# Layer-norm statistics pipelined one pair deeper: squares moved to the scalar engine, in-place centring on Pool, and a new schedule for all five engines

A Trainium2 kernel in raw Bass, reviewed for correctness before it was run.

## The reference

~~~python
import numpy as np
import jax
import jax.numpy as jnp
def _softmax(x, axis=-1):
    return jax.nn.softmax(x, axis=axis)
def _gelu(x):
    return jax.nn.gelu(x, approximate=True)
def _silu(x):
    return jax.nn.silu(x)
def _sigmoid(x):
    return jax.nn.sigmoid(x)
def _layernorm(x, axis=-1, eps=1e-05):
    m = jnp.mean(x, axis=axis, keepdims=True)
    v = jnp.var(x, axis=axis, keepdims=True)
    return (x - m) / jnp.sqrt(v + eps)
def _scatter_add(tgt, idx, src, axis=0):
    return tgt.at[idx].add(src)
def _segment_sum(src, seg, n):
    return jax.ops.segment_sum(src, seg, n)
kernel_name = 'mk_xattn_seq_d1_seqx_r8_237627'
def setup_inputs(seed: int=0):
    np.random.seed(seed)
    _w = jnp.asarray
    def _rec_inputs():
        import jax
        import jax.numpy as jnp
        _rk = jax.random.key(seed)
        x = -0.0002928 + 1 * jax.random.normal(jax.random.fold_in(_rk, 1), (64, 64, 256), jnp.float32)
        _lenS = 64 - jax.random.randint(jax.random.fold_in(_rk, 7), (64,), 0, max(1, 64 // 4) + 1, jnp.int32)
        _lenS2 = 64 - jax.random.randint(jax.random.fold_in(_rk, 8), (64,), 0, max(1, 64 // 4) + 1, jnp.int32)
        _ctx_2048P = jax.random.normal(jax.random.fold_in(_rk, 11), (64, 16, 256), jnp.float32)
        _ctx_2048c = jax.random.dirichlet(jax.random.fold_in(_rk, 511), 0.3 * jnp.ones((16,), jnp.float32), (64, 64))
        _ctx_2048t = jnp.einsum('bsk,bkd->bsd', _ctx_2048c, _ctx_2048P)
        _ctx_2048t = _ctx_2048t * jax.lax.rsqrt(jnp.mean(jnp.square(_ctx_2048t)) + 1e-12) * 0.953939
        ctx_2048 = -1.39393e-06 + 0.999914 * (_ctx_2048t + 0.3 * jax.random.normal(jax.random.fold_in(_rk, 611), (64, 64, 256), jnp.float32))
        return (x, ctx_2048)
    x, ctx_2048 = _rec_inputs()
    def _L0_xattn_setup():
        import jax, jax.numpy as jnp
        import numpy as np
        N, C, S, S2, H, CTX = (4, 64, 256, 256, 8, 64)
        EPS = 1e-05
        key = jax.random.key(seed)
        ks = jax.random.split(key, 6)
        sd = lambda fan: 1.0 / np.sqrt(fan)
        return {'input': jax.random.normal(ks[0], (N, C, S), jnp.float32), 'context': jax.random.normal(ks[1], (N, CTX, S2), jnp.float32), 'gamma': jnp.ones((C,), jnp.float32), 'beta': jnp.zeros((C,), jnp.float32), 'Wq': jax.random.normal(ks[2], (C * H, C), jnp.float32) * sd(C), 'bq': jnp.zeros((C * H,), jnp.float32), 'Wkv': jax.random.normal(ks[3], (C * H * 2, CTX), jnp.float32) * sd(CTX), 'bkv': jnp.zeros((C * H * 2,), jnp.float32), 'Wo': jax.random.normal(ks[4], (C, C * H), jnp.float32) * sd(C * H), 'bo': jnp.zeros((C,), jnp.float32)}
    _L0_xattn_all = _L0_xattn_setup()
    _L0_xattn_in = {k: v for k, v in _L0_xattn_all.items() if k in ('gamma', 'beta', 'Wq', 'bq', 'Wkv', 'bkv', 'Wo', 'bo')}
    del _L0_xattn_all
    return {'x': x, 'ctx_2048': ctx_2048, 'L0_xattn_gamma': _L0_xattn_in['gamma'], 'L0_xattn_beta': _L0_xattn_in['beta'], 'L0_xattn_Wq': _L0_xattn_in['Wq'], 'L0_xattn_bq': _L0_xattn_in['bq'], 'L0_xattn_Wkv': _L0_xattn_in['Wkv'], 'L0_xattn_bkv': _L0_xattn_in['bkv'], 'L0_xattn_Wo': _L0_xattn_in['Wo'], 'L0_xattn_bo': _L0_xattn_in['bo']}
def reference(x, ctx_2048, L0_xattn_gamma, L0_xattn_beta, L0_xattn_Wq, L0_xattn_bq, L0_xattn_Wkv, L0_xattn_bkv, L0_xattn_Wo, L0_xattn_bo):
    import jax
    import jax.numpy as jnp
    def _L0_xattn_ref(input, context, gamma, beta, Wq, bq, Wkv, bkv, Wo, bo):
        import jax, jax.numpy as jnp
        import numpy as np
        N, C, S, S2, H, CTX = (4, 64, 256, 256, 8, 64)
        EPS = 1e-05
        n, c, s = input.shape
        h = H
        mu = jnp.mean(input, axis=(1, 2), keepdims=True)
        var = jnp.var(input, axis=(1, 2), keepdims=True)
        xn = (input - mu) * jax.lax.rsqrt(var + EPS)
        xn = xn * gamma[None, :, None] + beta[None, :, None]
        q = jnp.einsum('oc,ncs->nos', Wq, xn) + bq[None, :, None]
        kv = jnp.einsum('od,nds->nos', Wkv, context) + bkv[None, :, None]
        q = q.reshape(n, h, c, s).transpose(0, 1, 3, 2)
        kv = kv.reshape(n, 2 * h, c, -1).transpose(0, 1, 3, 2)
        k, v = (kv[:, :h], kv[:, h:])
        scale = c ** (-0.25)
        att = jax.nn.softmax(jnp.einsum('nhqc,nhkc->nhqk', q * scale, k * scale), axis=-1)
        y = jnp.einsum('nhqk,nhkc->nhqc', att, v)
        y = y.transpose(0, 1, 3, 2).reshape(n, h * c, s)
        out = jnp.einsum('co,nos->ncs', Wo, y) + bo[None, :, None]
        return input + out
    x = _L0_xattn_ref(x, ctx_2048, L0_xattn_gamma, L0_xattn_beta, L0_xattn_Wq, L0_xattn_bq, L0_xattn_Wkv, L0_xattn_bkv, L0_xattn_Wo, L0_xattn_bo)
    return x
_drawn_inputs = setup_inputs
def setup_inputs(seed=0):
    import zlib
    import numpy as np
    out = dict(_drawn_inputs(seed))
    spreads = {'L0_xattn_gamma': (1.0, 0.2),
     'L0_xattn_beta': (0.0, 0.1),
     'L0_xattn_bq': (0.0, 0.1),
     'L0_xattn_bkv': (0.0, 0.1),
     'L0_xattn_bo': (0.0, 0.1)}
    factors = {}
    for name, (base, spread) in spreads.items():
        noise = np.random.default_rng([zlib.crc32(name.encode()), seed]).standard_normal(out[name].shape)
        drawn = base * np.exp(spread * noise) if base else spread * noise
        out[name] = jnp.asarray(drawn.astype(out[name].dtype))
    for name, factor in factors.items():
        out[name] = (out[name] * factor).astype(out[name].dtype)
    return out
~~~

## The kernel before

This version passed the check below.

~~~python
from contextlib import ExitStack
import concourse.bass as bass
from concourse import mybir
F32 = mybir.dt.float32
ALU = mybir.AluOpType
ACT = mybir.ActivationFunctionType
AX = mybir.AxisListType
B, C, S = 64, 64, 256
K, CK = 256, 64
H = 8
EPS = 1e-5
SCALE = float(C) ** -0.5
PS = 2
NPAIR = B // PS
UNITS = PS * H
STEPS = UNITS // 2
QT = S // 128
HP = H // 2
KB = K // 32
QB = 4
PAIRS_OF_BANKS = 2
SLOTS = 4
MIXES = 4
def at(kind, *times):
    return [(time, kind, i) for i, time in enumerate(times)]
PE_ORDER = (at('scores', 0.00, 1.12, 3.45, 4.98, 7.20, 10.10, 10.87, 13.52)
            + at('mix', 18.00, 18.76, 20.22, 21.75, 22.51, 23.96, 24.73, 25.42) + at('project_out', 30.21)
            + at('project_in', -4.44, -3.75) + at('mean', -16.22) + at('var', -15.24))
ACT_ORDER = (at('exp', 1.93, 3.39, 5.57, 7.31, 9.13, 12.04, 13.84, 15.63) + at('t', -2.59, -0.79, 1.00, 1.43)
             + at('z', 26.50, 27.24))
DVE_ORDER = (at('weights', -2.64, 0.96) + at('max', 0.98, 2.44, 4.61, 6.36, 8.18, 11.09, 11.92, 14.52)
             + at('recip', 4.28, 6.30, 8.04, 9.87, 10.78, 13.60, 15.35, 18.38)
             + at('turn', 7.19, 9.01, 9.93, 12.75, 13.66, 15.41, 19.42, 21.45) + at('moments', -30.11)
             + at('mean_var', -28.73) + at('spread', -15.74) + at('sample_var', -14.19)
             + at('turn_context', 4.34) + at('result', 32.64))
POOL_ORDER = (at('divide', 5.51, 6.92, 8.33, 10.63, 12.04, 13.80, 15.54, 18.58) + at('root', -12.01)
              + at('norm', -10.47, -6.26))
SYNC_ORDER = (at('load_x', -5.06) + at('load_c', 14.52) + at('load_ct', 5.14) + at('spread_context', 4.94)
              + at('residual', 24.64) + at('store', 33.14))
def in_order(order):
    return sorted(order, key=lambda work: work[0] % UNITS)
class Pair:
    def __init__(self, j, c):
        self.j, self.c = j, c
    def shift(self, n):
        return Pair(self.j, self.c + n)
    def exists(self):
        return not isinstance(self.j, int) or 0 <= self.c < NPAIR
    def first(self):
        return isinstance(self.j, int) and self.c == 0
    def parity(self):
        return self.c % 2
    def count(self, per_pair, k):
        return self.j * (2 * per_pair) + (per_pair * self.c + k)
    def dma_count(self, k):
        return self.j * 16 + 16 * (self.c // 2 + k)
    def rows(self):
        return self.j * (2 * PS) + PS * self.c
def work(pair, order):
    for at, kind, item in in_order(order):
        owner = pair.shift(-int(at // UNITS))
        if owner.exists():
            yield kind, item, owner
def wait(eng, sem, value):
    if not isinstance(value, int) or value > 0:
        eng.wait_ge(sem, value)
def on_both_halves(vector):
    return vector.unsqueeze(0).broadcast_to([2, C])
def walk(eng, steps):
    for c in range(-3, 3):
        steps(Pair(0, c))
    with eng.Fori(0, (NPAIR - 8) // 2) as j:
        steps(Pair(j, 3))
        steps(Pair(j, 4))
    for c in range(NPAIR - 5, NPAIR + 2):
        steps(Pair(0, c))
def build(nc, x, ctx, gamma, beta, Wq, bq, Wkv, bkv, Wo, bo, out):
    stack = ExitStack()
    with stack:
        def sb(name, shape, dt=F32):
            return stack.enter_context(nc.sbuf_tensor(name, shape, dt))
        def pb(name, shape):
            return stack.enter_context(nc.psum_tensor(name, shape, F32))
        def sem(name):
            return stack.enter_context(nc.semaphore(name))
        wq2 = sb("wq2", [128, HP, 2, C])
        wk = sb("wk", [128, HP, CK])
        wv2 = sb("wv2", [128, HP, 2, CK])
        wo = sb("wo", [C, H * C])
        bq_col = sb("bq_col", [128, HP])
        bv_col = sb("bv_col", [128, HP])
        bo2 = sb("bo2", [128, 1])
        gamma2 = sb("gamma2", [128, 1])
        beta_col = sb("beta_col", [C, 1])
        gamma_scaled = sb("gamma_scaled", [128, 1])
        qk = sb("qk", [128, H, CK])
        qk_gamma = sb("qk_gamma", [128, H, CK])
        d_part = sb("d_part", [128, HP])
        d_col = sb("d_col", [128, HP])
        wo_t2 = sb("wo_t2", [128, HP, 2, C])
        u = sb("u", [128, HP, C])
        out_bias = sb("out_bias", [128, 1])
        ident = sb("ident", [128, 128])
        ones = sb("ones", [128, 128])
        minus_half = sb("minus_half", [128, PS])
        x2 = [sb(f"x2_{i}", [128, PS, S]) for i in range(2)]
        c2 = [sb(f"c2_{i}", [128, PS, K]) for i in range(2)]
        x_res = [sb(f"x_res_{i}", [128, S]) for i in range(2)]
        ctx_rows = sb("ctx_rows", [128, PS, 2, K // QB])
        ctx_turned = sb("ctx_turned", [128, KB // QB, PS, C])
        ctx_keys = [sb(f"ctx_keys_{i}", [128, KB, PS, C]) for i in range(2)]
        moments = sb("moments", [128, PS, 6])
        mean_var = sb("mean_var", [128, PS, 2])
        mean = sb("mean", [128, PS])
        centred = sb("centred", [128, PS])
        squared = sb("squared", [128, PS])
        spread = sb("spread", [128, PS])
        variance = sb("variance", [128, PS])
        rstd = sb("rstd", [128, PS])
        xhat = sb("xhat", [128, PS, S])
        t = [sb(f"t_{i}", [128, HP, PS, S]) for i in range(2)]
        neg_max = sb("neg_max", [128, STEPS, 2 * QT])
        denom = sb("denom", [128, STEPS, 2 * QT])
        recip = sb("recip", [128, STEPS, 2 * QT])
        probs = sb("probs", [128, SLOTS, 2 * QT, K])
        probs_t = [sb(f"probs_t_{i}", [128, PS, KB, 2, HP, QT, 32]) for i in range(2)]
        z_sb = sb("z_sb", [128, PS, HP, S])
        y = [sb(f"y_{i}", [128, S]) for i in range(2)]
        fill = [pb(f"fill_{i}", [128, 2, 512]) for i in range(PAIRS_OF_BANKS)]
        z = pb("z", [128, QB, 512])
        qk_loaded = sem("qk_loaded")
        weights_loaded = sem("weights_loaded")
        x_loaded = [sem(f"x_loaded_{i}") for i in range(2)]
        c_loaded = [sem(f"c_loaded_{i}") for i in range(2)]
        ctx_rows_loaded = sem("ctx_rows_loaded")
        ctx_keys_loaded = [sem(f"ctx_keys_loaded_{i}") for i in range(2)]
        x_res_loaded = [sem(f"x_res_loaded_{i}") for i in range(2)]
        y_free = [sem(f"y_free_{i}") for i in range(2)]
        consts_ready = sem("consts_ready")
        w_mm = sem("w_mm")
        w_act = sem("w_act")
        w_dve = sem("w_dve")
        moments_ready = sem("moments_ready")
        mean_var_ready = sem("mean_var_ready")
        mean_summed = sem("mean_summed")
        centred_ready = sem("centred_ready")
        squared_ready = sem("squared_ready")
        spread_ready = sem("spread_ready")
        var_summed = sem("var_summed")
        variance_ready = sem("variance_ready")
        rstd_ready = sem("rstd_ready")
        xhat_ready = sem("xhat_ready")
        ctx_turned_ready = sem("ctx_turned_ready")
        projected = sem("projected")
        t_ready = sem("t_ready")
        scored = sem("scored")
        max_ready = sem("max_ready")
        exp_ready = sem("exp_ready")
        recip_ready = sem("recip_ready")
        probs_ready = sem("probs_ready")
        turned = sem("turned")
        mixed = sem("mixed")
        z_ready = sem("z_ready")
        summed_out = sem("summed_out")
        y_ready = sem("y_ready")
        qk_weights = [(gamma2[:, :], on_both_halves(gamma))] + [
            (wq2[:, :, i, :], Wq.rearrange("(p r) c -> r p c", r=128)) for i in range(2)]
        out_weights = [(wo[:, :], Wo), (bv_col[:, :], bkv[H * C:2 * H * C].rearrange("(p r) -> r p", r=128)),
                       (bo2[:, :], on_both_halves(bo))]
        k_weights = [(wk[:, :, :], Wkv[0:H * C, :].rearrange("(p r) c -> r p c", r=128))]
        v_weights = [(beta_col[:, :], beta.unsqueeze(1)), (bq_col[:, :], bq.rearrange("(p r) -> r p", r=128))] + [
            (wv2[:, :, i, :], Wkv[H * C:2 * H * C, :].rearrange("(p r) c -> r p c", r=128)) for i in range(2)]
        QK_DMAS = len(qk_weights) + len(k_weights)
        OTHER_DMAS = len(out_weights) + len(v_weights)
        def load_weights(eng, weights, loaded):
            for dst, src in weights:
                eng.dma_start(dst, src, allow_slow_non_contiguous=True).then_inc(loaded, 16)
        block = stack.enter_context(nc.Block())
        @block.sync
        def _(sync):
            def load_x(pair, row):
                p = pair.parity()
                src = x[bass.ds(row, PS), :, :].rearrange("s c q -> c s q")
                for half in range(2):
                    sync.dma_start(x2[p][64 * half:64 * half + 64, :, :], src).then_inc(x_loaded[p], 16)
            def load_c(pair, row):
                p = pair.parity()
                src = ctx[bass.ds(row, PS), :, :].rearrange("s c q -> c s q")
                for half in range(2):
                    sync.dma_start(c2[p][64 * half:64 * half + 64, :, :], src).then_inc(c_loaded[p], 16)
            def load_ct(row):
                for g in range(QB):
                    src = ctx[bass.ds(row, PS), :, K // QB * g:K // QB * (g + 1)].rearrange("s (e j) k -> j s e k", j=32)
                    sync.dma_start(ctx_rows[32 * g:32 * g + 32, :, :, :], src).then_inc(ctx_rows_loaded, 16)
            load_x(Pair(0, 0), 0)
            for p in range(2):
                sync.sem_inc(y_free[p], 16)
            load_weights(sync, k_weights, qk_loaded)
            load_c(Pair(0, 0), 0)
            load_weights(sync, v_weights, weights_loaded)
            load_x(Pair(0, 1), 2)
            load_ct(0)
            load_c(Pair(0, 1), 2)
            AHEAD = {"load_x": 2, "load_c": 2, "load_ct": 1}
            def steps(pair):
                rows = {}
                for kind, item, owner in work(pair, SYNC_ORDER):
                    if kind != "spread_context":
                        row = owner.shift(AHEAD.get(kind, 0)).rows()
                        rows[kind] = row if isinstance(row, int) else sync.snap(row)
                for kind, item, owner in work(pair, SYNC_ORDER):
                    p = owner.parity()
                    if kind == "load_x" and owner.shift(2).exists():
                        wait(sync, xhat_ready, owner.count(PS, PS))
                        load_x(owner.shift(2), rows[kind])
                    elif kind == "load_c" and owner.shift(2).exists():
                        wait(sync, scored, owner.count(STEPS, STEPS))
                        load_c(owner.shift(2), rows[kind])
                    elif kind == "load_ct" and owner.shift(1).exists():
                        wait(sync, ctx_turned_ready, owner.count(1, 1))
                        load_ct(rows[kind])
                    elif kind == "spread_context":
                        wait(sync, ctx_turned_ready, owner.count(1, 1))
                        for g in range(QB):
                            for a in range(QB):
                                sync.dma_start(ctx_keys[p][32 * a:32 * a + 32, 2 * g:2 * g + 2, :, :],
                                               ctx_turned[32 * g:32 * g + 32, :, :, :]).then_inc(ctx_keys_loaded[p], 16)
                    elif kind == "residual":
                        if owner.shift(-2).exists():
                            wait(sync, y_ready, owner.shift(-2).count(1, 1))
                        sync.dma_start(x_res[p][:, :], x[bass.ds(rows[kind], PS), :, :].rearrange("s c q -> (s c) q")
                                       ).then_inc(x_res_loaded[p], 16)
                    elif kind == "store":
                        wait(sync, y_ready, owner.count(1, 1))
                        sync.dma_start(out[bass.ds(rows[kind], PS), :, :].rearrange("s c q -> (s c) q"),
                                       y[p][:, :]).then_inc(y_free[p], 16)
            walk(sync, steps)
            for p in range(2):
                sync.wait_ge(y_free[p], 16 * (NPAIR // 2 + 1))
        @block.tensor
        def _(pe):
            def query_key_products():
                pe.wait_ge(qk_loaded, 16 * QK_DMAS)
                for h in range(H):
                    r = 64 * (h % 2)
                    mm = pe.matmul(fill[0][:, h % 2, CK * (h // 2):CK * (h // 2) + CK],
                                   wq2[r:r + 64, h // 2, :, :], wk[r:r + 64, h // 2, :], start=True, stop=True)
                mm.then_inc(w_mm, 1)
                pe.wait_ge(weights_loaded, 16 * OTHER_DMAS)
                for p in range(HP):
                    mm = pe.transpose(fill[1][:, 1, C * p:C * p + C], wo[:, 128 * p:128 * p + 128], ident[0:64, 0:64])
                mm.then_inc(w_mm, 1)
                pe.wait_ge(w_act, 3)
                for p in range(HP):
                    pe.matmul(fill[1][:, 0, p:p + 1], qk[0:64, 2 * p:2 * p + 2, :], beta_col[:, :], start=True, stop=True)
                for p in range(HP):
                    for r in (0, 64):
                        mm = pe.matmul(fill[1][r:r + 64, 0, HP + p:HP + p + 1], wk[r:r + 64, p, :],
                                       bq_col[r:r + 64, p:p + 1], start=True, stop=True)
                mm.then_inc(w_mm, 1)
                pe.wait_ge(w_dve, 1)
            def output_value_products():
                pe.wait_ge(w_act, 5)
                pe.wait_ge(w_dve, 3)
                banks = (fill[1][:, 1, :], fill[0][:, 1, :])
                for h in range(H):
                    r = 64 * (h % 2)
                    mm = pe.matmul(banks[h % 2][:, C * (h // 2):C * (h // 2) + C],
                                   wv2[r:r + 64, h // 2, :, :], wo_t2[r:r + 64, h // 2, 0, :], start=True, stop=True)
                mm.then_inc(w_mm, 1)
                for p in range(HP):
                    mm = pe.matmul(fill[1][:, 0, 0:1], wo_t2[:, p, :, :], bv_col[:, p:p + 1],
                                   start=(p == 0), stop=(p == HP - 1))
                mm.then_inc(w_mm, 1)
            def scores(pair, k):
                s, hp, p = k // HP, k % HP, pair.parity()
                banks = fill[k % PAIRS_OF_BANKS]
                if k == 0:
                    wait(pe, c_loaded[p], pair.dma_count(1) * 2)
                if s == 0:
                    wait(pe, t_ready, pair.count(HP, hp + 1))
                if pair.first() and k == 0:
                    pe.wait_ge(w_act, 7)
                if pair.first() and k == 1:
                    pe.wait_ge(w_dve, 4)
                owner, before = (pair, k - PAIRS_OF_BANKS) if k >= PAIRS_OF_BANKS else (pair.shift(-1), k - PAIRS_OF_BANKS + STEPS)
                if owner.exists():
                    wait(pe, exp_ready, owner.count(UNITS, 2 * before + 2))
                for qt in range(QT):
                    for o in range(2):
                        r = 64 * o
                        mm = pe.matmul(banks[:, o, K * qt:K * qt + K], t[p][r:r + 64, hp, s, 128 * qt:128 * qt + 128],
                                       c2[p][r:r + 64, s, :], start=True, stop=True)
                mm.then_inc(scored, 1)
            def project_in(pair, i):
                if i == 0:
                    wait(pe, xhat_ready, pair.count(PS, PS))
                if pair.shift(-2).exists():
                    wait(pe, z_ready, pair.shift(-2).count(2, i + 1))
                for o in range(2):
                    r = 64 * o
                    hp = 2 * i + o
                    mm = pe.matmul(z[:, hp, :], qk_gamma[r:r + 64, 2 * hp:2 * hp + 2, :], xhat[r:r + 64, :, :],
                                   start=True, stop=True)
                mm.then_inc(projected, 1)
            def mix(pair, i):
                s, p = i // MIXES, pair.parity()
                if i == 0:
                    wait(pe, turned, pair.count(STEPS, HP))
                    wait(pe, ctx_keys_loaded[p], pair.dma_count(1) * (4 * QB))
                    if pair.shift(-1).exists():
                        wait(pe, y_ready, pair.shift(-1).count(1, 1))
                    if pair.shift(1).exists():
                        wait(pe, t_ready, pair.shift(1).count(HP, HP))
                    if pair.shift(2).exists():
                        wait(pe, variance_ready, pair.shift(2).count(1, 1))
                elif i == MIXES:
                    wait(pe, turned, pair.count(STEPS, STEPS))
                for b in range(KB // MIXES * (i % MIXES), KB // MIXES * (i % MIXES + 1)):
                    for g in range(2):
                        for a in range(QB):
                            r = 32 * a
                            mm = pe.matmul(z[64 * g:64 * g + 64, a, S * s:S * s + S], ctx_keys[p][r:r + 32, b, s, :],
                                           probs_t[p][r:r + 32, s, b, g, :, :, :], start=(b == 0), stop=(b == KB - 1))
                if i % MIXES == MIXES - 1:
                    mm.then_inc(mixed, 1)
            def project_out(pair):
                wait(pe, z_ready, pair.count(2, 2))
                if pair.shift(2).exists():
                    wait(pe, t_ready, pair.shift(2).count(HP, 1))
                for hp in range(HP):
                    for s in range(PS):
                        mm = pe.matmul(z[64 * s:64 * s + 64, 0, 0:S], u[:, hp, :], z_sb[:, s, hp, :],
                                       start=(hp == 0), stop=(hp == HP - 1))
                mm.then_inc(summed_out, 1)
            def sum_means(pair):
                wait(pe, mean_var_ready, pair.count(PS, PS))
                if pair.shift(-1).exists():
                    wait(pe, t_ready, pair.shift(-1).count(HP, 2))
                if pair.shift(-1).exists():
                    wait(pe, variance_ready, pair.shift(-1).count(1, 1))
                pe.matmul(z[:, 1, 0:PS], ones[:, :], mean_var[:, :, 0], start=True, stop=True).then_inc(mean_summed, 1)
            def sum_spreads(pair):
                wait(pe, spread_ready, pair.count(1, 1))
                pe.matmul(z[:, 1, PS:2 * PS], ones[:, :], spread[:, :], start=True, stop=True).then_inc(var_summed, 1)
            def steps(pair):
                for kind, item, owner in work(pair, PE_ORDER):
                    if kind == "scores":
                        scores(owner, item)
                    elif kind == "mix":
                        mix(owner, item)
                    elif kind == "project_out":
                        project_out(owner)
                    elif kind == "project_in":
                        if owner.first():
                            if item == 0:
                                query_key_products()
                            else:
                                output_value_products()
                        project_in(owner, item)
                    elif kind == "mean":
                        sum_means(owner)
                    else:
                        sum_spreads(owner)
            pe.wait_ge(consts_ready, 4)
            walk(pe, steps)
        @block.scalar
        def _(act):
            def query_key_steps():
                act.wait_ge(qk_loaded, 16 * QK_DMAS)
                act.mul(gamma_scaled[:, :], gamma2[:, :], SCALE).then_inc(w_act, 1)
                act.wait_ge(w_mm, 1)
                for i in range(2):
                    act.copy(qk[:, i::2, :], fill[0][:, i, 0:HP * CK].rearrange("r (p c) -> r p c", p=HP)
                             ).then_inc(w_act, 1)
                act.wait_ge(w_mm, 2)
                for i in range(2):
                    act.copy(wo_t2[:, :, i, :], fill[1][:, 1, 0:HP * C].rearrange("r (p c) -> r p c", p=HP)
                             ).then_inc(w_act, 1)
                act.wait_ge(w_dve, 3)
            def output_value_steps():
                act.wait_ge(w_mm, 4)
                banks = (fill[1][:, 1, :], fill[0][:, 1, :])
                for i in range(2):
                    r = 64 * i
                    act.copy(u[r:r + 64, :, :], banks[i][r:r + 64, 0:HP * C].rearrange("r (p c) -> r p c", p=HP)
                             ).then_inc(w_act, 1)
            def exponentials(pair, k):
                wait(act, max_ready, pair.count(STEPS, k + 1))
                owner, before = (pair, k - SLOTS) if k >= SLOTS else (pair.shift(-1), k - SLOTS + STEPS)
                if owner.exists():
                    wait(act, turned, owner.count(STEPS, before + 1))
                for o in range(2):
                    bank = fill[k % PAIRS_OF_BANKS][:, o, :]
                    for qt in range(QT):
                        g = QT * o + qt
                        ins = act.activation(probs[:, k % SLOTS, g, :], bank[:, K * qt:K * qt + K], ACT.Exp,
                                             bias=neg_max[:, k, g:g + 1], accum_out=denom[:, k, g:g + 1])
                    ins.then_inc(exp_ready, 1)
            def query_rows(pair, hp):
                if hp % 2 == 0:
                    wait(act, projected, pair.count(HP // 2, hp // 2 + 1))
                if pair.shift(-2).exists():
                    wait(act, scored, pair.shift(-2).count(STEPS, HP + hp + 1))
                act.activation(t[pair.parity()][:, hp, :, :], z[:, hp, :], ACT.Identity,
                               bias=d_col[:, hp:hp + 1]).then_inc(t_ready, 1)
            def copy_z(pair, i):
                wait(act, mixed, pair.count(PS, PS))
                if i == 0 and pair.shift(-1).exists():
                    wait(act, summed_out, pair.shift(-1).count(1, 1))
                act.copy(z_sb[:, :, :, :].rearrange("p s h (t a j) -> p a (s h t) j", t=QT, a=QB)[:, 2 * i:2 * i + 2, :, :],
                         z[:, 2 * i:2 * i + 2, :].rearrange("p a (g j) -> p a g j", j=32)).then_inc(z_ready, 1)
            def steps(pair):
                for kind, item, owner in work(pair, ACT_ORDER):
                    if kind == "t":
                        if owner.first():
                            if item == 0:
                                query_key_steps()
                            elif item == 2:
                                output_value_steps()
                        query_rows(owner, item)
                    elif kind == "exp":
                        exponentials(owner, item)
                    else:
                        copy_z(owner, item)
            load_weights(act, qk_weights, qk_loaded)
            load_weights(act, out_weights, weights_loaded)
            walk(act, steps)
        @block.vector
        def _(dve):
            def query_key_steps():
                dve.wait_ge(w_act, 3)
                dve.tensor_scalar(qk_gamma[:, :, :], qk[:, :, :], gamma_scaled[:, 0:1], None, ALU.mult
                                  ).then_inc(w_dve, 1)
                dve.wait_ge(w_mm, 3)
                dve.tensor_scalar(d_part[:, :], fill[1][:, 0, 0:HP], SCALE, None, ALU.mult).then_inc(w_dve, 1)
                dve.wait_ge(w_dve, 2)
                dve.scalar_tensor_tensor(out=d_col[:, :], in0=fill[1][:, 0, HP:2 * HP], scalar=SCALE, in1=d_part[:, :],
                                         op0=ALU.mult, op1=ALU.add).then_inc(w_dve, 1)
            def output_value_steps():
                dve.wait_ge(w_mm, 5)
                dve.tensor_tensor(out_bias[:, :], fill[1][:, 0, 0:1], bo2[:, :], ALU.add).then_inc(w_dve, 1)
            def row_max(pair, k):
                wait(dve, scored, pair.count(STEPS, k + 1))
                dve.tensor_reduce(neg_max[:, k, :],
                                  fill[k % PAIRS_OF_BANKS][:, :, :].rearrange("p o (t k) -> p (o t) k", t=QT),
                                  AX.X, ALU.max, negate=True).then_inc(max_ready, 1)
            def reciprocal(pair, k):
                wait(dve, exp_ready, pair.count(UNITS, 2 * k + 2))
                dve.reciprocal(recip[:, k, :], denom[:, k, :]).then_inc(recip_ready, 1)
            def turn(pair, k):
                wait(dve, probs_ready, pair.count(STEPS, k + 1))
                s, hp, p = k // HP, k % HP, pair.parity()
                if hp == 0 and pair.shift(-2).exists():
                    wait(dve, mixed, pair.shift(-2).count(PS, s + 1))
                dve.transpose(probs_t[p][:, s, :, :, hp, :, :].rearrange("p b o t j -> p o t b j"),
                              probs[:, k % SLOTS, :, :].rearrange("p (o t) (b j) -> p o t b j", t=QT, j=32)
                              ).then_inc(turned, 1)
            def turn_context(pair):
                wait(dve, ctx_rows_loaded, pair.count(16 * QB, 16 * QB))
                if pair.shift(-1).exists():
                    before = pair.shift(-1)
                    wait(dve, ctx_keys_loaded[before.parity()], before.dma_count(1) * (4 * QB))
                dve.transpose(ctx_turned[:, :, :, :].rearrange("p b s (e j) -> p (s e) b j", j=32),
                              ctx_rows[:, :, :, :].rearrange("p s e (b i) -> p (s e) b i", i=32)).then_inc(ctx_turned_ready, 1)
            def channel_moments(pair):
                p = pair.parity()
                wait(dve, x_loaded[p], pair.dma_count(1) * 2)
                for s in range(PS):
                    dve.bn_stats(moments[:, s, :], x2[p][:, s, :]).then_inc(moments_ready, 1)
            def channel_mean_var(pair):
                for s in range(PS):
                    dve.bn_aggr(mean_var[:, s, :], moments[:, s, :]).then_inc(mean_var_ready, 1)
            def channel_spread(pair):
                wait(dve, mean_summed, pair.count(1, 1))
                if pair.shift(-1).exists():
                    wait(dve, xhat_ready, pair.shift(-1).count(PS, PS))
                dve.tensor_copy(mean[:, :], z[:, 1, 0:PS]).then_inc(centred_ready, 1)
                dve.tensor_tensor(centred[:, :], mean_var[:, :, 0], z[:, 1, 0:PS], ALU.subtract
                                  ).then_inc(centred_ready, 1)
                wait(dve, centred_ready, pair.count(2, 2))
                dve.tensor_tensor(squared[:, :], centred[:, :], centred[:, :], ALU.mult).then_inc(squared_ready, 1)
                wait(dve, squared_ready, pair.count(1, 1))
                dve.tensor_tensor(spread[:, :], squared[:, :], mean_var[:, :, 1], ALU.add).then_inc(spread_ready, 1)
            def sample_variance(pair):
                wait(dve, var_summed, pair.count(1, 1))
                dve.tensor_scalar(variance[:, :], z[:, 1, PS:2 * PS], EPS, None, ALU.add).then_inc(variance_ready, 1)
            def result(pair):
                p = pair.parity()
                wait(dve, summed_out, pair.count(1, 1))
                wait(dve, x_res_loaded[p], pair.dma_count(1))
                wait(dve, y_free[p], pair.dma_count(1))
                dve.scalar_tensor_tensor(out=y[p][:, :], in0=z[:, 0, 0:S], scalar=out_bias[:, 0:1], in1=x_res[p][:, :],
                                         op0=ALU.add, op1=ALU.add).then_inc(y_ready, 1)
            def steps(pair):
                for kind, item, owner in work(pair, DVE_ORDER):
                    if kind == "weights":
                        if owner.first() and item == 0:
                            query_key_steps()
                        elif owner.first():
                            output_value_steps()
                    elif kind == "max":
                        row_max(owner, item)
                    elif kind == "recip":
                        reciprocal(owner, item)
                    elif kind == "turn":
                        turn(owner, item)
                    elif kind == "moments":
                        channel_moments(owner)
                        wait(dve, moments_ready, owner.count(PS, PS))
                    elif kind == "mean_var":
                        channel_mean_var(owner)
                    elif kind == "spread":
                        channel_spread(owner)
                    elif kind == "sample_var":
                        sample_variance(owner)
                    elif kind == "turn_context":
                        turn_context(owner)
                    elif kind == "result":
                        result(owner)
            walk(dve, steps)
        @block.gpsimd
        def _(pool):
            pool.memset(ident[:, :], 0.0).then_inc(consts_ready, 1)
            pool.memset(ones[:, :], 1.0 / 128).then_inc(consts_ready, 1)
            pool.memset(minus_half[:, :], -0.5).then_inc(consts_ready, 1)
            pool.wait_ge(consts_ready, 3)
            pool.affine_select(out=ident[:, :], in_=ident[:, :], compare_op=ALU.not_equal, fill=1.0, base=0,
                               pattern=[[-1, 128]], channel_multiplier=1).then_inc(consts_ready, 1)
            def divide(pair, k):
                wait(pool, recip_ready, pair.count(STEPS, k + 1))
                p = probs[:, k % SLOTS, :, :]
                pool.tensor_tensor(p, p, recip[:, k, :].unsqueeze(2).broadcast_to([128, 2 * QT, K]), ALU.mult
                                   ).then_inc(probs_ready, 1)
            def inverse_root(pair):
                wait(pool, variance_ready, pair.count(1, 1))
                wait(pool, x_loaded[pair.parity()], pair.dma_count(1) * 2)
                if pair.shift(-1).exists():
                    wait(pool, xhat_ready, pair.shift(-1).count(PS, PS))
                    wait(pool, projected, pair.shift(-1).count(HP // 2, HP // 2))
                pool.tensor_tensor(rstd[:, :], variance[:, :], minus_half[:, :], ALU.pow).then_inc(rstd_ready, 1)
            def normalise(pair, s):
                p = pair.parity()
                pool.tensor_scalar(xhat[:, s, :], x2[p][:, s, :], mean[:, s:s + 1], rstd[:, s:s + 1],
                                   ALU.subtract, ALU.mult).then_inc(xhat_ready, 1)
            def steps(pair):
                for kind, item, owner in work(pair, POOL_ORDER):
                    if kind == "divide":
                        divide(owner, item)
                    elif kind == "root":
                        inverse_root(owner)
                        wait(pool, rstd_ready, owner.count(1, 1))
                    else:
                        normalise(owner, item)
            walk(pool, steps)
_INS = ["x", "ctx_2048", "L0_xattn_gamma", "L0_xattn_beta", "L0_xattn_Wq", "L0_xattn_bq", "L0_xattn_Wkv",
        "L0_xattn_bkv", "L0_xattn_Wo", "L0_xattn_bo"]
def kernel(**inputs):
    import numpy as np
    import concourse.bacc as bacc
    from concourse.bass_utils import run_bass_kernel_spmd
    nc = bacc.Bacc("TRN2", target_bir_lowering=False, num_devices=1)
    arrays, args = {}, []
    for name in _INS:
        a = np.ascontiguousarray(inputs[name])
        arrays[f"in_{name}"] = a
        args.append(nc.dram_tensor(f"in_{name}", a.shape, mybir.dt.from_np(a.dtype), kind="ExternalInput").ap())
    args.append(nc.dram_tensor("out", (B, C, S), F32, kind="ExternalOutput").ap())
    build(nc, *args)
    r = run_bass_kernel_spmd(nc, [arrays], core_ids=[0])
    return r.results[0]["out"]
~~~

## The change

The change takes the normalisation statistics off the critical path. Moments and means are computed a pair earlier, with `mean_var` and `mean` double-buffered. The square of the centred channel means moves from the vector engine to the scalar engine, and the addition of the within-channel variance becomes a second accumulating matmul. Pool subtracts the mean in place in `x2` before the inverse root is known, then normalises with one multiply, and the engine orders are retimed to match.

~~~diff
--- before.py
+++ after.py
@@ -22,22 +22,22 @@
 SLOTS = 4
 MIXES = 4
 def at(kind, *times):
     return [(time, kind, i) for i, time in enumerate(times)]
-PE_ORDER = (at('scores', 0.00, 1.12, 3.45, 4.98, 7.20, 10.10, 10.87, 13.52)
-            + at('mix', 18.00, 18.76, 20.22, 21.75, 22.51, 23.96, 24.73, 25.42) + at('project_out', 30.21)
-            + at('project_in', -4.44, -3.75) + at('mean', -16.22) + at('var', -15.24))
-ACT_ORDER = (at('exp', 1.93, 3.39, 5.57, 7.31, 9.13, 12.04, 13.84, 15.63) + at('t', -2.59, -0.79, 1.00, 1.43)
-             + at('z', 26.50, 27.24))
-DVE_ORDER = (at('weights', -2.64, 0.96) + at('max', 0.98, 2.44, 4.61, 6.36, 8.18, 11.09, 11.92, 14.52)
-             + at('recip', 4.28, 6.30, 8.04, 9.87, 10.78, 13.60, 15.35, 18.38)
-             + at('turn', 7.19, 9.01, 9.93, 12.75, 13.66, 15.41, 19.42, 21.45) + at('moments', -30.11)
-             + at('mean_var', -28.73) + at('spread', -15.74) + at('sample_var', -14.19)
-             + at('turn_context', 4.34) + at('result', 32.64))
-POOL_ORDER = (at('divide', 5.51, 6.92, 8.33, 10.63, 12.04, 13.80, 15.54, 18.58) + at('root', -12.01)
-              + at('norm', -10.47, -6.26))
-SYNC_ORDER = (at('load_x', -5.06) + at('load_c', 14.52) + at('load_ct', 5.14) + at('spread_context', 4.94)
-              + at('residual', 24.64) + at('store', 33.14))
+PE_ORDER = (at('scores', 0.00, 1.50, 3.83, 5.37, 7.58, 10.49, 11.25, 13.91)
+            + at('mix', 18.38, 19.14, 20.59, 22.13, 22.90, 24.35, 25.11, 25.80) + at('project_out', 30.59)
+            + at('project_in', -4.06, -3.37) + at('mean', -31.26) + at('var', -15.24))
+ACT_ORDER = (at('exp', 2.24, 3.89, 6.01, 7.76, 9.52, 12.42, 14.22, 16.01) + at('t', -2.21, -0.41, 1.38, 1.81)
+             + at('z', 26.89, 27.62) + at('square', -22.87))
+DVE_ORDER = (at('weights', -2.26, 1.34) + at('max', 0.98, 2.93, 5.05, 6.81, 8.56, 11.47, 12.87, 14.81)
+             + at('recip', 4.99, 6.75, 8.50, 9.40, 12.81, 14.74, 15.70, 19.77)
+             + at('turn', 7.64, 9.46, 10.35, 13.88, 15.76, 18.07, 20.13, 21.89) + at('moments', -35.70)
+             + at('mean_var', -34.29) + at('centre', -30.20) + at('sample_var', -14.18)
+             + at('turn_context', 3.83) + at('result', 32.62))
+POOL_ORDER = (at('divide', 6.07, 7.47, 8.88, 10.29, 13.01, 14.93, 17.03, 19.96) + at('root', -13.56)
+              + at('norm', -15.66, -10.63))
+SYNC_ORDER = (at('load_x', -9.43) + at('load_c', 14.91) + at('load_ct', 4.63) + at('spread_context', 4.43)
+              + at('residual', 24.62) + at('store', 33.12))
 def in_order(order):
     return sorted(order, key=lambda work: work[0] % UNITS)
 class Pair:
     def __init__(self, j, c):
@@ -109,13 +109,12 @@
         ctx_rows = sb("ctx_rows", [128, PS, 2, K // QB])
         ctx_turned = sb("ctx_turned", [128, KB // QB, PS, C])
         ctx_keys = [sb(f"ctx_keys_{i}", [128, KB, PS, C]) for i in range(2)]
         moments = sb("moments", [128, PS, 6])
-        mean_var = sb("mean_var", [128, PS, 2])
-        mean = sb("mean", [128, PS])
+        mean_var = [sb(f"mean_var_{i}", [128, PS, 2]) for i in range(2)]
+        mean = [sb(f"mean_{i}", [128, PS]) for i in range(2)]
         centred = sb("centred", [128, PS])
         squared = sb("squared", [128, PS])
-        spread = sb("spread", [128, PS])
         variance = sb("variance", [128, PS])
         rstd = sb("rstd", [128, PS])
         xhat = sb("xhat", [128, PS, S])
         t = [sb(f"t_{i}", [128, HP, PS, S]) for i in range(2)]
@@ -144,12 +143,12 @@
         mean_var_ready = sem("mean_var_ready")
         mean_summed = sem("mean_summed")
         centred_ready = sem("centred_ready")
         squared_ready = sem("squared_ready")
-        spread_ready = sem("spread_ready")
         var_summed = sem("var_summed")
         variance_ready = sem("variance_ready")
         rstd_ready = sem("rstd_ready")
+        x_centred = sem("x_centred")
         xhat_ready = sem("xhat_ready")
         ctx_turned_ready = sem("ctx_turned_ready")
         projected = sem("projected")
         t_ready = sem("t_ready")
@@ -210,9 +209,9 @@
                         rows[kind] = row if isinstance(row, int) else sync.snap(row)
                 for kind, item, owner in work(pair, SYNC_ORDER):
                     p = owner.parity()
                     if kind == "load_x" and owner.shift(2).exists():
-                        wait(sync, xhat_ready, owner.count(PS, PS))
+                        wait(sync, xhat_ready, owner.count(1, 1))
                         load_x(owner.shift(2), rows[kind])
                     elif kind == "load_c" and owner.shift(2).exists():
                         wait(sync, scored, owner.count(STEPS, STEPS))
                         load_c(owner.shift(2), rows[kind])
@@ -293,9 +292,9 @@
                                        c2[p][r:r + 64, s, :], start=True, stop=True)
                 mm.then_inc(scored, 1)
             def project_in(pair, i):
                 if i == 0:
-                    wait(pe, xhat_ready, pair.count(PS, PS))
+                    wait(pe, xhat_ready, pair.count(1, 1))
                 if pair.shift(-2).exists():
                     wait(pe, z_ready, pair.shift(-2).count(2, i + 1))
                 for o in range(2):
                     r = 64 * o
@@ -313,8 +312,10 @@
                     if pair.shift(1).exists():
                         wait(pe, t_ready, pair.shift(1).count(HP, HP))
                     if pair.shift(2).exists():
                         wait(pe, variance_ready, pair.shift(2).count(1, 1))
+                    if pair.shift(3).exists():
+                        wait(pe, centred_ready, pair.shift(3).count(2, 2))
                 elif i == MIXES:
                     wait(pe, turned, pair.count(STEPS, STEPS))
                 for b in range(KB // MIXES * (i % MIXES), KB // MIXES * (i % MIXES + 1)):
                     for g in range(2):
@@ -335,15 +336,22 @@
                 mm.then_inc(summed_out, 1)
             def sum_means(pair):
                 wait(pe, mean_var_ready, pair.count(PS, PS))
                 if pair.shift(-1).exists():
-                    wait(pe, t_ready, pair.shift(-1).count(HP, 2))
+                    wait(pe, centred_ready, pair.shift(-1).count(2, 2))
+                if pair.shift(-2).exists():
+                    wait(pe, variance_ready, pair.shift(-2).count(1, 1))
+                    wait(pe, t_ready, pair.shift(-2).count(HP, 2))
+                pe.matmul(z[:, 1, 0:PS], ones[:, :], mean_var[pair.parity()][:, :, 0], start=True, stop=True
+                          ).then_inc(mean_summed, 1)
+            def sum_spreads(pair):
+                wait(pe, squared_ready, pair.count(PS, PS))
                 if pair.shift(-1).exists():
                     wait(pe, variance_ready, pair.shift(-1).count(1, 1))
-                pe.matmul(z[:, 1, 0:PS], ones[:, :], mean_var[:, :, 0], start=True, stop=True).then_inc(mean_summed, 1)
-            def sum_spreads(pair):
-                wait(pe, spread_ready, pair.count(1, 1))
-                pe.matmul(z[:, 1, PS:2 * PS], ones[:, :], spread[:, :], start=True, stop=True).then_inc(var_summed, 1)
+                    wait(pe, t_ready, pair.shift(-1).count(HP, 2))
+                pe.matmul(z[:, 1, PS:2 * PS], ones[:, :], squared[:, :], start=True, stop=False)
+                pe.matmul(z[:, 1, PS:2 * PS], ones[:, :], mean_var[pair.parity()][:, :, 1], start=False, stop=True
+                          ).then_inc(var_summed, 1)
             def steps(pair):
                 for kind, item, owner in work(pair, PE_ORDER):
                     if kind == "scores":
                         scores(owner, item)
@@ -403,8 +411,13 @@
                 if pair.shift(-2).exists():
                     wait(act, scored, pair.shift(-2).count(STEPS, HP + hp + 1))
                 act.activation(t[pair.parity()][:, hp, :, :], z[:, hp, :], ACT.Identity,
                                bias=d_col[:, hp:hp + 1]).then_inc(t_ready, 1)
+            def squares(pair):
+                wait(act, centred_ready, pair.count(2, 2))
+                for s in range(PS):
+                    act.activation(squared[:, s:s + 1], centred[:, s:s + 1], ACT.Identity, scale=centred[:, s:s + 1]
+                                   ).then_inc(squared_ready, 1)
             def copy_z(pair, i):
                 wait(act, mixed, pair.count(PS, PS))
                 if i == 0 and pair.shift(-1).exists():
                     wait(act, summed_out, pair.shift(-1).count(1, 1))
@@ -420,8 +433,10 @@
                                 output_value_steps()
                         query_rows(owner, item)
                     elif kind == "exp":
                         exponentials(owner, item)
+                    elif kind == "square":
+                        squares(owner)
                     else:
                         copy_z(owner, item)
             load_weights(act, qk_weights, qk_loaded)
             load_weights(act, out_weights, weights_loaded)
@@ -469,20 +484,19 @@
                 for s in range(PS):
                     dve.bn_stats(moments[:, s, :], x2[p][:, s, :]).then_inc(moments_ready, 1)
             def channel_mean_var(pair):
                 for s in range(PS):
-                    dve.bn_aggr(mean_var[:, s, :], moments[:, s, :]).then_inc(mean_var_ready, 1)
-            def channel_spread(pair):
+                    dve.bn_aggr(mean_var[pair.parity()][:, s, :], moments[:, s, :]).then_inc(mean_var_ready, 1)
+            def centre(pair):
+                p = pair.parity()
                 wait(dve, mean_summed, pair.count(1, 1))
                 if pair.shift(-1).exists():
-                    wait(dve, xhat_ready, pair.shift(-1).count(PS, PS))
-                dve.tensor_copy(mean[:, :], z[:, 1, 0:PS]).then_inc(centred_ready, 1)
-                dve.tensor_tensor(centred[:, :], mean_var[:, :, 0], z[:, 1, 0:PS], ALU.subtract
+                    wait(dve, var_summed, pair.shift(-1).count(1, 1))
+                if pair.shift(-2).exists():
+                    wait(dve, xhat_ready, pair.shift(-2).count(1, 1))
+                dve.tensor_copy(mean[p][:, :], z[:, 1, 0:PS]).then_inc(centred_ready, 1)
+                dve.tensor_tensor(centred[:, :], mean_var[p][:, :, 0], z[:, 1, 0:PS], ALU.subtract
                                   ).then_inc(centred_ready, 1)
-                wait(dve, centred_ready, pair.count(2, 2))
-                dve.tensor_tensor(squared[:, :], centred[:, :], centred[:, :], ALU.mult).then_inc(squared_ready, 1)
-                wait(dve, squared_ready, pair.count(1, 1))
-                dve.tensor_tensor(spread[:, :], squared[:, :], mean_var[:, :, 1], ALU.add).then_inc(spread_ready, 1)
             def sample_variance(pair):
                 wait(dve, var_summed, pair.count(1, 1))
                 dve.tensor_scalar(variance[:, :], z[:, 1, PS:2 * PS], EPS, None, ALU.add).then_inc(variance_ready, 1)
             def result(pair):
@@ -509,10 +523,10 @@
                         channel_moments(owner)
                         wait(dve, moments_ready, owner.count(PS, PS))
                     elif kind == "mean_var":
                         channel_mean_var(owner)
-                    elif kind == "spread":
-                        channel_spread(owner)
+                    elif kind == "centre":
+                        centre(owner)
                     elif kind == "sample_var":
                         sample_variance(owner)
                     elif kind == "turn_context":
                         turn_context(owner)
@@ -533,26 +547,35 @@
                 pool.tensor_tensor(p, p, recip[:, k, :].unsqueeze(2).broadcast_to([128, 2 * QT, K]), ALU.mult
                                    ).then_inc(probs_ready, 1)
             def inverse_root(pair):
                 wait(pool, variance_ready, pair.count(1, 1))
-                wait(pool, x_loaded[pair.parity()], pair.dma_count(1) * 2)
                 if pair.shift(-1).exists():
-                    wait(pool, xhat_ready, pair.shift(-1).count(PS, PS))
+                    wait(pool, xhat_ready, pair.shift(-1).count(1, 1))
+                pool.tensor_tensor(rstd[:, :], variance[:, :], minus_half[:, :], ALU.pow).then_inc(rstd_ready, 1)
+            def subtract_mean(pair):
+                p = pair.parity()
+                wait(pool, centred_ready, pair.count(2, 2))
+                wait(pool, x_loaded[p], pair.dma_count(1) * 2)
+                pool.tensor_tensor(x2[p][:, :, :], x2[p][:, :, :], mean[p][:, :].unsqueeze(2).broadcast_to([128, PS, S]),
+                                   ALU.subtract).then_inc(x_centred, 1)
+            def normalise(pair):
+                p = pair.parity()
+                wait(pool, x_centred, pair.count(1, 1))
+                wait(pool, rstd_ready, pair.count(1, 1))
+                if pair.shift(-1).exists():
                     wait(pool, projected, pair.shift(-1).count(HP // 2, HP // 2))
-                pool.tensor_tensor(rstd[:, :], variance[:, :], minus_half[:, :], ALU.pow).then_inc(rstd_ready, 1)
-            def normalise(pair, s):
-                p = pair.parity()
-                pool.tensor_scalar(xhat[:, s, :], x2[p][:, s, :], mean[:, s:s + 1], rstd[:, s:s + 1],
-                                   ALU.subtract, ALU.mult).then_inc(xhat_ready, 1)
+                pool.tensor_tensor(xhat[:, :, :], x2[p][:, :, :], rstd[:, :].unsqueeze(2).broadcast_to([128, PS, S]),
+                                   ALU.mult).then_inc(xhat_ready, 1)
             def steps(pair):
                 for kind, item, owner in work(pair, POOL_ORDER):
                     if kind == "divide":
                         divide(owner, item)
                     elif kind == "root":
                         inverse_root(owner)
-                        wait(pool, rstd_ready, owner.count(1, 1))
+                    elif item == 0:
+                        subtract_mean(owner)
                     else:
-                        normalise(owner, item)
+                        normalise(owner)
             walk(pool, steps)
 _INS = ["x", "ctx_2048", "L0_xattn_gamma", "L0_xattn_beta", "L0_xattn_Wq", "L0_xattn_bq", "L0_xattn_Wkv",
         "L0_xattn_bkv", "L0_xattn_Wo", "L0_xattn_bo"]
 def kernel(**inputs):
~~~

## The check

The check is the build for the chip, then a run in the instruction-level simulator with its race detector on. The run must end, and the outputs must be finite and agree with the reference within bounds. The ways it can end:

A. it passes
B. a data race: two accesses to the same memory (SBUF, PSUM or DRAM) that nothing orders, a PSUM bank conflict among them
C. a semaphore race: a wait that different increments can meet, or an increment or clear that is not ordered with a wait and can change what the wait sees
D. deadlock or hang: instructions wait on each other for ever, whether the build finds the cycle, the simulator stops, or the run times out
E. NaN or inf turns up in an output or on the way
F. wrong values: finite, but they differ from the reference by more than the check allows
G. a read of memory that was never written or still holds another tile's data, or an access out of bounds
H. the build refuses the kernel: no space, an operand or instruction that the hardware rules do not allow, or a check of the builder such as low-precision accumulation
I. the chip stops the program with an error

## The review, before the run

**PSUM bank 1 of `z` (least trusted).** It holds the means (columns 0:2), the variances (2:4), `project_in` for hp=1 and the mix for a=1. At step c, PE runs mean(c+2) at 0.74 and var(c+1) at 0.76. DVE runs centre(c+2) at 1.80 and sample_var(c+1) at 1.82.
- The danger is DVE reading columns 0:2 while var(c+1) writes columns 2:4 of the same bank. `centre` has `wait(dve, var_summed, pair.shift(-1).count(1, 1))`, which is exactly var(c+1), so both matmuls are done before the read.
- mean(c+2) waits for `centred_ready`(c+1), `variance_ready`(c) and `t_ready`(c) at 4c+2. The last project_in before it is pair c, whose bank 1 is read by t(c,1), so `shift(-2)` is right.
- mix(c-1) waits for `variance_ready`(c+1) and `centred_ready`(c+2), so it and the later project_in(c+1) follow both DVE reads.
- No mix exists at c=-1 and c=0. At c=-1, ACT's square(1) waits for `centred_ready`=4 before the `w_act` increments that PE waits for. At c=0, square(2) precedes exp(0,4), which scores(0,6) waits for before project_in(1,0). Reads by sample_var are covered through `xhat_ready`.

**Accumulation.** The two var matmuls are adjacent, `start=True` then `start=False`. No mix group is open at 0.76, since mix runs from 2.38 to 9.80. The start clears written-bits and leaves data, as the Trainium skill's PSUM page says, so the means survive. `scores` already relies on this with two starts per bank.

**SBUF buffers.**
- `mean_var[p]`: bn_aggr(c+3) at 13.71 follows sample_var(c+1), which waited for var_summed(c+1), the last reader. Safe.
- `mean[p]`: centre(c+2) waits for xhat_ready(c), which follows subtract_mean(c). Safe.
- `centred` and `squared`: both are released by var_summed of the previous pair, which centre awaits and squares inherits through `centred_ready`. Safe.
- `variance`: sample_var(c+1) has no direct wait for root(c). var(c+1) waits for t_ready(c), which comes from project_in(c) and xhat_ready(c). This also covers pair 31, where centre(32) does not exist.
- `rstd`: root waits for xhat_ready of the previous pair. `xhat`: normalise waits for `projected` of the previous pair.
- `x2`: bn_stats finishes before centred_ready, so the in-place subtract is ordered after it. load_x refills after xhat_ready, which follows both Pool operations. The residual comes from DRAM, so the in-place change does not reach it.
- `moments`: bn_stats(c+4) follows centre(c+3), hence bn_aggr(c+3).

**Counts.** `xhat_ready` now rises by 1 per pair, and all four waits use `count(1, 1)`. `squared_ready` rises by 2 and is awaited as `count(PS, PS)`. `centred_ready` rises by 2. For pair 6+2j, x_loaded[0] is awaited at 128+32j, which is four loads of 32.

**Deadlock.** Every wait points to an earlier nominal time, the start-up waits on `w_act` and `w_dve` apart. Tight cases:
- mean at -31.26 needs t of pair-2 at -32.41.
- centre at -30.20 needs var of pair-1 at -31.24.
- mix at 18.38 needs centre at 17.80, variance at 17.82 and t at 17.81.
- project_in at -4.06 needs z at -5.11.
- divide at 13.01 needs recip at 12.81.
- moments at -35.70 needs load_x at -41.43.

The earliest work is moments(0) at step -3, where `walk` begins. At c=-1, DVE waits in moments(2) for a load gated on xhat_ready(0), which needs only sample_var(0), already issued. The last moments, pair 31, is at step 28, and its load is issued at step 28.

**Older buffers under the new order.** `probs`, `recip`, `denom`, `probs_t`, `ctx_keys`, `z_sb` and bank 0 keep their waits or the program orders they relied on. For example, result(c-2) still precedes turn_context(c).

**Build and numerics.** The `scale=centred[:, s:s+1]` pointer is a legal [128,1] operand. Pool's broadcast operands match the existing `divide`. The Identity `activation` call with the default bias is new here, a small risk. The arithmetic is the same mean(centred²)+mean(var)+EPS in fp32.

Chances: A 0.88, B 0.05, C 0.01, D 0.02, E 0.005, F 0.01, G 0.005, H 0.015, I 0.005.

Forecast: A

## The result

The version passed the check. It also gave the right result on a Trainium2 chip.

## Why

**The outcome.** The check passed and the chip gave the right result. The code accounts for this place by place. No run with a wait left out is shown, so every "would have broken" below is reasoned from the code and marked not run.

**PSUM bank 1 of `z`.** At step c, PE issues mean(c+2) at position 0.74 and var(c+1) at 0.76. DVE runs centre(c+2) at 1.80 and sample_var(c+1) at 1.82.
- The means lie in columns 0:2 and the variances in 2:4 of one bank, so disjoint columns do not keep PE and DVE apart.
- `wait(dve, var_summed, pair.shift(-1).count(1, 1))` in `centre` does. For owner c+2 it names var(c+1), so both variance matmuls have finished before DVE reads the means.
- The same wait frees `centred` and `squared`, because var(c+1) waited for squares(c+1).
- Without it, the read could meet the write in one bank (not run).

**Handing the bank on.** mix(c-1) now waits for `centred_ready` of `pair.shift(3)`, which is c+2. The older `variance_ready` wait alone would name sample_var(c+1). That follows centre(c+2) on DVE, so the new line makes the order explicit. In steps -1 and 0 no mix exists. There project_in waits for `xhat_ready`, which lies behind sample_var and so behind the centre before it on DVE.

**The accumulating variance.** The `start=True, stop=False` matmul and the `start=False, stop=True` matmul are adjacent in `sum_spreads`. The start clears written-bits but leaves the means' data. If mean's own `start=True` had fallen between the two, on the chip the second would have overwritten the first, and the between-channel part would be lost (not run).

**Double buffers.** bn_aggr(c+3) runs at position 13.71 of step c, while var(c+2) reads `mean_var` only at step c+1.
- With one `mean_var`, the variance would be overwritten first (not run).
- With two, bn_aggr(c+3) reuses the buffer of c+1, whose last reader var(c+1) was awaited by sample_var(c+1) at 1.82.
- `mean` needs two under the waits as written: subtract_mean(c+2) reads it on Pool at 0.34 of step c+1, centre(c+3) writes it on DVE at 1.80 of the same step, and the `xhat_ready` wait of `pair.shift(-2)` in `centre` frees only the buffer two pairs back.

**In-place `x2`.** bn_stats has read `x2` before `centred_ready`, which `subtract_mean` awaits. `normalise` awaits `x_centred`. `load_x` awaits `xhat_ready`. The residual is loaded from `x` in DRAM, so centring in place cannot spoil it.

**Changed counts.** `xhat_ready` now rises by one per pair, and its waits in `load_x`, `project_in`, `centre` and `inverse_root` all use `count(1, 1)`. A `count(PS, PS)` left behind would have asked for twice the increments and hung (not run). `squared_ready` rises by two and is awaited as `count(PS, PS)`.

**The deeper pipeline.** moments at -35.70 has owner c+3, so its first use is step -3, where `walk` begins. The loop reaches c=26, so c+3 is 29, inside the 32 pairs. A time below -48 would have put moments(0) before the walk starts (not run).

**Numbers.** mean(centred²) plus mean(within-channel variance) plus `EPS` is the old sum, reached by two accumulating matmuls instead of a DVE add and one matmul.

**Not settled.** Nothing shown tells whether the new schedule is faster. Which waits are strictly needed is not settled by any run either.

## On a chip

A PSUM collision on the chip depends on two engines meeting in one bank and quadrant, and the Trainium skill's page on PSUM says the hardware reports it as an error and does not arbitrate. Here the orders rest on semaphores and on each engine's program order rather than on timing, and the one chip result shown is right; nothing shown covers repeated runs.

## The review in hindsight

The forecast was right. The step that decided it was working out step positions from the order tables and finding that `centre` waits for "exactly var(c+1)", whose matmuls write the shared bank beside the means. Listing the tight nominal times then supported the answer on deadlock, and the first trips, where no mix exists to order bank 1, and the last pair were handled separately.

Two places were thinner. "Every wait points to an earlier nominal time" was backed by the tight cases only. The "Older buffers under the new order" paragraph named one example without saying why it matters: spread_context(c) refills `ctx_keys[p]` with no direct wait on mix(c-2). It waits for `ctx_turned_ready`, and turn_context(c) at 3.83 sits behind result(c-2) at 0.62 on DVE, which waited for `summed_out`. There are other routes, such as store(c-2) at 1.12 on Sync, which waits for `y_ready` of c-2 ahead of spread_context at 4.43. They rest on the order tables, which a retiming can change silently, so the buffer deserved the chain. The default bias of Identity was left as "a small risk"; the build and run closed it.

## What to carry to other kernels

When a pipeline is made one trip deeper, work out from the schedule which trip each producer and consumer serves in one step, then check every buffer for a write that now comes before the last read, or that no wait or explicit drain, at the write or earlier on its engine, holds behind it. Treat a PSUM bank as one resource even where the columns are disjoint, and name the wait that orders each engine's access. When an operation is merged or split, recount its semaphore's increments against every wait, and check the first and last trips, where a wait on a missing trip drops out.
